# Mixture-of-experts phase: smaller expert row tiles, gate and up products sharing one PSUM bank, and a down projection that trails by two experts

A Trainium2 kernel in raw Bass, reviewed for correctness before it was run.

## The reference

~~~python
import numpy as np
import jax
import jax.numpy as jnp
def _softmax(x, axis=-1):
    return jax.nn.softmax(x, axis=axis)
def _gelu(x):
    return jax.nn.gelu(x, approximate=True)
def _silu(x):
    return jax.nn.silu(x)
def _sigmoid(x):
    return jax.nn.sigmoid(x)
def _layernorm(x, axis=-1, eps=1e-05):
    m = jnp.mean(x, axis=axis, keepdims=True)
    v = jnp.var(x, axis=axis, keepdims=True)
    return (x - m) / jnp.sqrt(v + eps)
def _scatter_add(tgt, idx, src, axis=0):
    return tgt.at[idx].add(src)
def _segment_sum(src, seg, n):
    return jax.ops.segment_sum(src, seg, n)
kernel_name = 'mk_flamingo_gated_d1_seqx_r4_68bb3c'
def setup_inputs(seed: int=0):
    np.random.seed(seed)
    _w = jnp.asarray
    def _rec_inputs():
        import jax
        import jax.numpy as jnp
        _rk = jax.random.key(seed)
        x = -0.0002928 + 1 * jax.random.normal(jax.random.fold_in(_rk, 1), (16, 112, 512), jnp.float32)
        _lenS = 112 - jax.random.randint(jax.random.fold_in(_rk, 7), (16,), 0, max(1, 112 // 4) + 1, jnp.int32)
        _lenS2 = 375 - jax.random.randint(jax.random.fold_in(_rk, 8), (16,), 0, max(1, 375 // 4) + 1, jnp.int32)
        _ctx_512P = jax.random.normal(jax.random.fold_in(_rk, 11), (16, 16, 128), jnp.float32)
        _ctx_512c = jax.random.dirichlet(jax.random.fold_in(_rk, 511), 0.3 * jnp.ones((16,), jnp.float32), (16, 375))
        _ctx_512t = jnp.einsum('bsk,bkd->bsd', _ctx_512c, _ctx_512P)
        _ctx_512t = _ctx_512t * jax.lax.rsqrt(jnp.mean(jnp.square(_ctx_512t)) + 1e-12) * 0.953939
        ctx_512 = 0.000227908 + 0.99994 * (_ctx_512t + 0.3 * jax.random.normal(jax.random.fold_in(_rk, 611), (16, 375, 128), jnp.float32))
        _g = jax.random.normal(jax.random.fold_in(_rk, 9001), (2, 1), jnp.float32)
        _g = jnp.sign(_g) * jnp.maximum(jnp.abs(_g), 1.0) + (_g == 0) * 1.0
        g_xattn = _g[0]
        g_ffn = _g[1]
        return (x, ctx_512, g_xattn, g_ffn)
    x, ctx_512, g_xattn, g_ffn = _rec_inputs()
    def _L0_xattn_setup():
        import jax, jax.numpy as jnp
        import numpy as np
        B, S, L = (2, 256, 256)
        DIM_Q, H, K, D_C, D_CQ, R = (512, 16, 128, 128, 384, 64)
        def _rope_tables(length, dim):
            inv = 1.0 / 10000.0 ** (jnp.arange(0, dim, 2, dtype=jnp.float32) / dim)
            f = jnp.arange(length, dtype=jnp.float32)[:, None] * inv[None, :]
            sin = jnp.repeat(jnp.sin(f), 2, axis=-1)
            cos = jnp.repeat(jnp.cos(f), 2, axis=-1)
            return (sin, cos)
        def _rotate_half(x):
            half = x.shape[-1] // 2
            return jnp.concatenate([-x[..., half:], x[..., :half]], axis=-1)
        def _apply_rope(x, sin, cos):
            return x * cos + _rotate_half(x) * sin
        key = jax.random.key(seed)
        ks = jax.random.split(key, 8)
        return {'hidden_q': jax.random.normal(ks[0], (B, S, DIM_Q), jnp.float32), 'kv_c': jax.random.normal(ks[1], (B, L, D_C), jnp.float32), 'Wq': jax.random.normal(ks[2], (H * K, DIM_Q), jnp.float32) / np.sqrt(DIM_Q).astype(np.float32), 'w_kc_q': jax.random.normal(ks[3], (H, K, D_CQ), jnp.float32) / np.sqrt(K).astype(np.float32), 'w_kc_kv': jax.random.normal(ks[4], (H, K, D_C), jnp.float32) / np.sqrt(K).astype(np.float32), 'W_qr': jax.random.normal(ks[5], (H, D_CQ, R), jnp.float32) / np.float32(np.sqrt(D_CQ) * np.sqrt(R)), 'W_kr': jax.random.normal(ks[6], (H, D_C, R), jnp.float32) / np.sqrt(D_C).astype(np.float32), 'Wo': jax.random.normal(ks[7], (DIM_Q, H * K), jnp.float32) / np.sqrt(H * K).astype(np.float32)}
    _L0_xattn_all = _L0_xattn_setup()
    _L0_xattn_in = {k: v for k, v in _L0_xattn_all.items() if k in ('Wq', 'w_kc_q', 'w_kc_kv', 'W_qr', 'W_kr', 'Wo')}
    del _L0_xattn_all
    def _L0_ffn_setup():
        import jax, jax.numpy as jnp
        import numpy as np
        H = 512
        E = 64
        I = 128
        SI = 128
        TOP_K = 8
        B, T = (2, 128)
        key = jax.random.key(seed)
        ks = jax.random.split(key, 8)
        s = 0.02
        return {'h': jax.random.normal(ks[0], (B, T, H), jnp.float32), 'gate_w': jax.random.normal(ks[1], (E, H), jnp.float32) * s, 'gu_w': jax.random.normal(ks[2], (E, 2 * I, H), jnp.float32) * s, 'dp_w': jax.random.normal(ks[3], (E, H, I), jnp.float32) * s, 'sh_gate_w': jax.random.normal(ks[4], (SI, H), jnp.float32) * s, 'sh_up_w': jax.random.normal(ks[5], (SI, H), jnp.float32) * s, 'sh_down_w': jax.random.normal(ks[6], (H, SI), jnp.float32) * s, 'sh_gate1_w': jax.random.normal(ks[7], (1, H), jnp.float32) * s}
    _L0_ffn_all = _L0_ffn_setup()
    _L0_ffn_in = {k: v for k, v in _L0_ffn_all.items() if k in ('gate_w', 'gu_w', 'dp_w', 'sh_gate_w', 'sh_up_w', 'sh_down_w', 'sh_gate1_w')}
    del _L0_ffn_all
    return {'x': x, 'ctx_512': ctx_512, 'g_xattn': g_xattn, 'g_ffn': g_ffn, 'L0_xattn_Wq': _L0_xattn_in['Wq'], 'L0_xattn_w_kc_q': _L0_xattn_in['w_kc_q'], 'L0_xattn_w_kc_kv': _L0_xattn_in['w_kc_kv'], 'L0_xattn_W_qr': _L0_xattn_in['W_qr'], 'L0_xattn_W_kr': _L0_xattn_in['W_kr'], 'L0_xattn_Wo': _L0_xattn_in['Wo'], 'L0_ffn_gate_w': _L0_ffn_in['gate_w'], 'L0_ffn_gu_w': _L0_ffn_in['gu_w'], 'L0_ffn_dp_w': _L0_ffn_in['dp_w'], 'L0_ffn_sh_gate_w': _L0_ffn_in['sh_gate_w'], 'L0_ffn_sh_up_w': _L0_ffn_in['sh_up_w'], 'L0_ffn_sh_down_w': _L0_ffn_in['sh_down_w'], 'L0_ffn_sh_gate1_w': _L0_ffn_in['sh_gate1_w']}
def reference(x, ctx_512, g_xattn, g_ffn, L0_xattn_Wq, L0_xattn_w_kc_q, L0_xattn_w_kc_kv, L0_xattn_W_qr, L0_xattn_W_kr, L0_xattn_Wo, L0_ffn_gate_w, L0_ffn_gu_w, L0_ffn_dp_w, L0_ffn_sh_gate_w, L0_ffn_sh_up_w, L0_ffn_sh_down_w, L0_ffn_sh_gate1_w):
    import jax
    import jax.numpy as jnp
    def _L0_xattn_ref(hidden_q, kv_c, Wq, w_kc_q, w_kc_kv, W_qr, W_kr, Wo):
        import jax, jax.numpy as jnp
        import numpy as np
        B, S, L = (2, 256, 256)
        DIM_Q, H, K, D_C, D_CQ, R = (512, 16, 128, 128, 384, 64)
        def _rope_tables(length, dim):
            inv = 1.0 / 10000.0 ** (jnp.arange(0, dim, 2, dtype=jnp.float32) / dim)
            f = jnp.arange(length, dtype=jnp.float32)[:, None] * inv[None, :]
            sin = jnp.repeat(jnp.sin(f), 2, axis=-1)
            cos = jnp.repeat(jnp.cos(f), 2, axis=-1)
            return (sin, cos)
        def _rotate_half(x):
            half = x.shape[-1] // 2
            return jnp.concatenate([-x[..., half:], x[..., :half]], axis=-1)
        def _apply_rope(x, sin, cos):
            return x * cos + _rotate_half(x) * sin
        Bv, Sv, _ = hidden_q.shape
        _, Lv, _ = kv_c.shape
        q_hk = (hidden_q @ Wq.T).reshape(Bv, Sv, H, K)
        q_big = jnp.einsum('bshk,hkq->bshq', q_hk, w_kc_q)
        sin_q, cos_q = _rope_tables(Sv, D_CQ)
        q_big = _apply_rope(q_big, sin_q[None, :, None, :], cos_q[None, :, None, :])
        sin_k, cos_k = _rope_tables(Lv, D_C)
        kv_r = _apply_rope(kv_c, sin_k[None], cos_k[None])
        q_r = jnp.einsum('bshq,hqr->bhsr', q_big, W_qr)
        k_r = jnp.einsum('bld,hdr->bhlr', kv_r, W_kr)
        scores = jnp.einsum('bhsr,bhlr->bhsl', q_r, k_r)
        attn = jax.nn.softmax(scores, axis=-1)
        ctx_c = jnp.einsum('bhsl,bld->bhsd', attn, kv_r)
        ctx_lat = jnp.einsum('bhsd,hkd->bhsk', ctx_c, w_kc_kv)
        ctx = ctx_lat.transpose(0, 2, 1, 3).reshape(Bv, Sv, H * K)
        return ctx @ Wo.T
    def _L0_ffn_ref(h, gate_w, gu_w, dp_w, sh_gate_w, sh_up_w, sh_down_w, sh_gate1_w):
        import jax, jax.numpy as jnp
        import numpy as np
        H = 512
        E = 64
        I = 128
        SI = 128
        TOP_K = 8
        B, T = (2, 128)
        Bb, Tt, Hh = h.shape
        x = h.reshape(Bb * Tt, Hh)
        N = x.shape[0]
        logits = x @ gate_w.T
        topv, topi = jax.lax.top_k(logits, TOP_K)
        rw = jax.nn.softmax(topv.astype(jnp.float32), axis=-1).astype(x.dtype)
        W = jnp.zeros((N, E), x.dtype).at[jnp.arange(N)[:, None], topi].set(rw)
        gu = jnp.einsum('nh,eih->nei', x, gu_w)
        gate, up = (gu[..., :I], gu[..., I:])
        inter = jax.nn.silu(gate) * up
        inter_w = inter * W[:, :, None]
        out = jnp.einsum('nei,ehi->nh', inter_w, dp_w)
        sh_inter = jax.nn.silu(x @ sh_gate_w.T) * (x @ sh_up_w.T)
        sh_out = sh_inter @ sh_down_w.T
        sh_g = jax.nn.sigmoid(x @ sh_gate1_w.T)
        out = out + sh_g * sh_out
        return out.reshape(Bb, Tt, Hh)
    x = x + jnp.tanh(g_xattn[0]) * _L0_xattn_ref(_layernorm(x, axis=-1), ctx_512, L0_xattn_Wq, L0_xattn_w_kc_q, L0_xattn_w_kc_kv, L0_xattn_W_qr, L0_xattn_W_kr, L0_xattn_Wo)
    x = x + jnp.tanh(g_ffn[0]) * _L0_ffn_ref(_layernorm(x, axis=-1), L0_ffn_gate_w, L0_ffn_gu_w, L0_ffn_dp_w, L0_ffn_sh_gate_w, L0_ffn_sh_up_w, L0_ffn_sh_down_w, L0_ffn_sh_gate1_w)
    return x
_drawn_inputs = setup_inputs
def setup_inputs(seed=0):
    import zlib
    import numpy as np
    out = dict(_drawn_inputs(seed))
    spreads = {}
    factors = {'L0_ffn_gate_w': 7.039,
     'L0_ffn_gu_w': 6.315,
     'L0_ffn_dp_w': 6.324,
     'L0_ffn_sh_gate_w': 4.96,
     'L0_ffn_sh_up_w': 4.904,
     'L0_ffn_sh_down_w': 4.897,
     'L0_ffn_sh_gate1_w': 8.0}
    for name, (base, spread) in spreads.items():
        noise = np.random.default_rng([zlib.crc32(name.encode()), seed]).standard_normal(out[name].shape)
        drawn = base * np.exp(spread * noise) if base else spread * noise
        out[name] = jnp.asarray(drawn.astype(out[name].dtype))
    for name, factor in factors.items():
        out[name] = (out[name] * factor).astype(out[name].dtype)
    return out
~~~

## The kernel before

This version passed the check below.

Parts that the change does not touch are left out, as marked.

~~~python
from contextlib import ExitStack
import numpy as np
import concourse.bass as bass
from concourse import mybir
F32 = mybir.dt.float32
F32R = mybir.dt.float32r
I32 = mybir.dt.int32
U32 = mybir.dt.uint32
ALU = mybir.AluOpType
ACT = mybir.ActivationFunctionType
AX_X = mybir.AxisListType.X
B, S, C = 16, 112, 512
L, D = 375, 128
H, K, Q, R = 16, 128, 384, 64
E, I, TOP = 64, 128, 8
EPS = 1e-5
P = 128
CJ = C // P
QC = 3
QW = Q // QC
QH = Q // 2
PERM = np.concatenate([np.arange(QW), QH + np.arange(QW), np.arange(QW, QH), QH + np.arange(QW, QH)])
LJ, LP = 3, L // 3
GB = 4
NG = B // GB
GT = GB * S
ROWS = H * S
RT = ROWS // P
SPAN = 2048
TR = 96
KINDS = ((4, 96, 3), (8, 92, 3), (8, 128, 2), (12, 120, 2), (16, 112, 2), (8, 104, 2), (8, 96, 2))
TILES = [(rows, n) for places, rows, n in KINDS for _ in range(places)]
CAPS = [rows * n for rows, n in TILES]
FIRST = [sum(n for _, n in TILES[:i]) for i in range(E + 1)]
CAP = max(CAPS)
ROUND = 1.5 * 2 ** 23
KY = TOP
YR = B * S * KY
def rope_tables(length, dim):
    inv = (1.0 / np.float32(10000.0) ** (np.arange(0, dim, 2, dtype=np.float32) / np.float32(dim))).astype(np.float32)
    f = (np.arange(length, dtype=np.float32)[:, None] * inv[None, :]).astype(np.float32)
    sin = np.repeat(np.sin(f), 2, axis=-1).astype(np.float32)
    cos = np.repeat(np.cos(f), 2, axis=-1).astype(np.float32)
    return sin, cos
def shape_constants():
# ... lines 46 to 54 left out
    return {
# ... lines 56 to 59 left out
        "c_expert": np.tile(np.arange(E, dtype=np.float32), (S, 1)),
        "c_token": np.ascontiguousarray(np.arange(B * S, dtype=np.int32).reshape(B, S).T),
        "c_minus_half": np.full((P, 1), -0.5, np.float32),
        "c_table": np.stack([np.tile(B * S + np.arange(SPAN, dtype=np.int32) % CAP, E).view(np.float32),
                             (YR + np.repeat(np.arange(E, dtype=np.int32), SPAN) * CAP
                              + np.tile(np.arange(SPAN, dtype=np.int32) % CAP, E)).astype(np.int32).view(np.float32),
                             np.zeros(E * SPAN, np.float32)], axis=1),
        "c_own_row": np.arange(S, dtype=np.float32)[:, None] * KY + np.arange(TOP, dtype=np.float32),
        "c_expert_entries": np.tile(np.arange(E, dtype=np.float32) * SPAN, (S, 1)),
        "c_lower_first": np.tile(-np.arange(E, dtype=np.float32) / E, (E, 1)),
        "c_lower_own": -np.arange(E, dtype=np.float32)[:, None] / E,
        "c_number": np.tile(np.arange(E, dtype=np.float32)[:, None], (1, E)),
# ... lines 72 to 75 left out
NQ = NG * H
CONTEXT_AT, FOLD_AT = 8, 2
NBK = -(-RT // 4)
TB = 4
TURN_LAG, ATTEND_LAG = 4, 2
ROPE_STEPS = ("cos", "sin left", "sin right", "add", "high", "low")
ROPE_AT = {5 + n: step for n, step in enumerate(ROPE_STEPS)}
ALL_LAGS = TURN_LAG + ATTEND_LAG + 1
HALF = GB // 2 * RT + ALL_LAGS
PASSES = [tuple(range(g * GB, (g + 1) * GB)) for g in range(NG - 1)] + [(B - 4, B - 3), (B - 2, B - 1)]
STEPS = ("norm", "turn", "router", "choose", "rank", "place", "scatter low", "scatter high")
STORE_LAG = 4
LEFT = (2, 2, 1, 0)
START = {2: (0, 12, 20, 28), 1: (0, 9, 18, 28)}
SCATTERS = {"scatter low": range(TOP // 2), "scatter high": range(TOP // 2, TOP),
            **{f"scatter {k}": range(k, k + 1) for k in range(TOP)}}
NR = 17
R_TOP, R_LEFT, R_MASK, R_CHOSEN, R_SHIFT, R_EACH, R_RANKED, R_POS, R_COUNT = 1, 3, 4, 5, 6, 7, 13, 16, 17
NF, NO, NX, NW, NV, NP = 3, 4, 8, 2, 4, 4
NE, NROW, NXE, NY, NC = 3, 12, 5, 3, 4
NG_AHEAD, NROW_AHEAD = 4, 5
CT = B * S // P
def left_over(g):
    return [*range((g + 1) * GB - LEFT[g], (g + 1) * GB)]
def slots(g, i):
    at = START[LEFT[g]][i]
    whole = {"turn": at + 2, "router": at + 4, "choose": at + 5, "rank": at + 7, "place": at + 8,
             **{f"scatter {k}": at + 9 + k for k in range(TOP)}}
    return {"stats": max(0, at - 2), "norm": max(1, at - 1), **(whole if i < GB - LEFT[g] else {})}
# ... lines 105 to 112 left out
        ({"turn": 0, "router": 1, "rank": 3}, {"turn": 2, "router": 4, "rank": 7})
    return [(step, b) for b, heads in zip(left_over(p - 1), at) for step, head in heads.items() if head == h]
LATE = {HALF + 2 + n * 3 // 2: (STEPS[n % len(STEPS)], B - GB + n // len(STEPS)) for n in range(2 * len(STEPS))}
B1, B2 = B - 2, B - 1
END = [("stats", B1), ("keep", B2), ("norm", B1), ("stats", B2), ("norm", B2), ("turn", B1), ("router", B1), ("turn", B2),
       ("choose", B1), ("rank", B1), ("router", B2), ("place", B1), ("scatter low", B1), ("scatter high", B1),
       ("choose", B2), ("rank", B2), ("place", B2), ("order", B2), ("scatter low", B2), ("scatter high", B2)]
ROPES = 7
POOL_FREE = [*range(4, 11), *range(15, 23)]
def rope_done(m):
    return ROPES * (m // QC) + (2, 4, 7)[m % QC]
def scaled_by(n):
    g, t = n // (GB * RT), n % (GB * RT) + 2
    if g == NG - 1 and HALF <= t:
        if n % 2 and t - HALF in POOL_FREE:
            return "pool"
        return ("act", "dve")[n % 2]
    return "pool"
SCALED = {}
# ... lines 132 to 153 left out
def build(nc, a, out):
    with ExitStack() as ctx:
        def kept(name, shape, dt=F32):
            return ctx.enter_context(nc.sbuf_tensor(name, shape, dt))
        def sem(name):
            return ctx.enter_context(nc.semaphore(name))
        bank = [ctx.enter_context(nc.psum_tensor(f"bank{i}", [P, 512], F32)) for i in range(8)]
        m_dram = nc.dram_tensor("m_dram", [H, QW, QC * D], F32).ap()
        wq_dram = nc.dram_tensor("wq_dram", [H, 2, P, CJ, K], F32).ap()
        wcq_dram = nc.dram_tensor("wcq_dram", [H, 2, K, Q], F32).ap()
        v_dram = nc.dram_tensor("v_dram", [H, 2, D, C], F32).ap()
        xn2_dram = nc.dram_tensor("xn2_dram", [B * S + CAP, C], F32).ap()
        table = nc.dram_tensor("table", [E * SPAN, 3], F32).ap()
        parts = nc.dram_tensor("parts", [YR + E * CAP, C], F32).ap()
        base = nc.dram_tensor("base", [B * S, C], F32).ap()
# ... lines 169 to 203 left out
        def sb(name, shape, dt=F32):
            return att_ctx.enter_context(nc.sbuf_tensor(name, shape, dt))
# ... lines 206 to 212 left out
        with ExitStack() as wo_ctx:
            wo = [wo_ctx.enter_context(nc.sbuf_tensor(f"wo{i}", [K, C], F32)) for i in range(NO)]
# ... lines 215 to 239 left out
        with ExitStack() as turn_ctx:
            def turn_sb(name, shape, dt=F32):
                return turn_ctx.enter_context(nc.sbuf_tensor(name, shape, dt))
# ... lines 243 to 248 left out
        q_t = [sb(f"q_t{p}", [D, GB, H, S], F32R) for p in "hl"]
        def q_rows(part, b, at, width):
            return q_t[part][:, b % GB, :, :].rearrange("d h s -> d (h s)")[:, at:at + width]
        att_ctx.close()
        with ExitStack() as expert_ctx:
            def expert_sb(name, shape, dt=F32):
                return expert_ctx.enter_context(nc.sbuf_tensor(name, shape, dt))
            w_gu = [expert_sb(f"w_gu{i}", [P, CJ, 2 * I]) for i in range(NE)]
            w_dp = [expert_sb(f"w_dp{i}", [I, C]) for i in range(NE)]
            w_gu_s = [[expert_sb(f"w_gu_s{i}{p}", [P, CJ, 2 * I], F32R) for p in "hl"] for i in range(2)]
            w_dp_s = [[expert_sb(f"w_dp_s{i}{p}", [I, C], F32R) for p in "hl"] for i in range(3)]
            xg_t = [[expert_sb(f"xg_t{i}{p}", [P, CJ * CAP], F32R) for p in "hl"] for i in range(2)]
            e_tanh = [expert_sb(f"e_tanh{i}", [I, CAP]) for i in range(2)]
            e_half = [expert_sb(f"e_half{i}", [I, CAP]) for i in range(2)]
            e_inner = [expert_sb(f"e_inner{i}", [I, CAP]) for i in range(2)]
            e_inner_s = [[expert_sb(f"e_inner_s{i}{p}", [I, CAP], F32R) for p in "hl"] for i in range(2)]
        p_in = [kept(f"p_in{i}", [P, KY, C]) for i in range(NC)]
        p_sum = [kept(f"p_sum{i}", [P, C]) for i in range(NC)]
        xs_t = [kept(f"xs_t{i}", [P, CJ, P]) for i in range(2)]
        sh_t = [kept(f"sh_t{i}", [P, I]) for i in range(2)]
        sh_v = [kept(f"sh_v{i}", [P, I]) for i in range(2)]
        sh_w = [kept(f"sh_w{i}", [P, I]) for i in range(2)]
        sh_wt = [kept(f"sh_wt{i}", [I, P]) for i in range(2)]
        x_g = [kept(f"x_g{i}", [P, 3, C]) for i in range(NXE)]
        y_sb = [[kept(f"y_sb{i}{t}", [P, C]) for t in range(3)] for i in range(NY)]
# ... lines 274 to 337 left out
        def wait_rows_put(eng):
            for x in range(E - NY, E):
                eng.wait_ge(s_put[x % NY], 16 * rows_put(x))
        def take(eng, name, value=1):
            eng.wait_ge(lp[name], value)
# ... lines 343 to 351 left out
        def sync(sp):
# ... lines 353 to 524 left out
            def load_expert(x):
                e = sp.value_load(order[0:1, x:x + 1], min_val=0, max_val=E - 1)
                if x >= NE:
                    sp.wait_ge(s_ws_v, 2 * (x - NE + 1))
                sp.dma_start(w_gu[x % NE][:], a["w_gu"][bass.ds(e, 1)].rearrange("one p j i -> p (one j) i"))\
                    .then_inc(s_ew[x % NE], 16)
                sp.dma_start(w_dp[x % NE][:], a["w_dp"][bass.ds(e, 1)].rearrange("one i c -> i (one c)"))\
                    .then_inc(s_ew[x % NE], 16)
            def load_rows(x):
                e = sp.value_load(order[0:1, x:x + 1], min_val=0, max_val=E - 1)
                size, n = TILES[x]
                if x >= NROW:
                    sp.wait_ge(s_put[(x - NROW) % NY], 16 * rows_put(x - NROW))
                sp.dma_start(t_rows[x % NROW][0:size, 0:n, :], table.rearrange("(e m) w -> e m w", m=SPAN)
                             [bass.ds(e, 1), 0:size * n, :].rearrange("one (p t) w -> p (one t) w", t=n))\
# ... lines 540 to 584 left out
        def tensor(pe):
            def products(out_ap, weights, moving, first, last):
                (wh, wl), (mh, ml) = weights, moving
                pe.matmul(out_ap, wh, mh, start=first, stop=False)
# ... lines 589 to 831 left out
                    n = FIRST[x] + t
                    if n >= 3:
                        pe.wait_ge(s_et_v, n - 2)
                    for j in range(CJ):
                        m = pe.transpose(bank[n % 3][:, j * size:(j + 1) * size], x_g[x % NXE][0:size, t, j * P:(j + 1) * P],
                                         ident[0:size, 0:size])
                    m.then_inc(s_et, 1)
            def inner(x):
                cap = CAPS[x]
                pe.wait_ge(s_ws_v, 2 * (x + 1))
                pe.wait_ge(s_et_v, FIRST[x + 1])
                for bk, at in ((3, 0), (4, I)):
                    if x:
                        pe.wait_ge(s_inner, 4 * (x - 1) + (1 if bk == 3 else 2))
                    for j in range(CJ):
                        m = products(bank[bk][:, 0:cap], [w[:, j, at:at + I] for w in w_gu_s[x % 2]],
                                     [t[:, j * cap:(j + 1) * cap] for t in xg_t[x % 2]], j == 0, j == CJ - 1)
                    m.then_inc(s_gate if bk == 3 else s_gu, 1)
            def down(x):
                size, tiles = TILES[x]
                pe.wait_ge(s_inner, 4 * (x + 1))
                for t in range(tiles):
                    if x and t < TILES[x - 1][1]:
                        pe.wait_ge(s_y, FIRST[x - 1] + t + 1)
                    products(bank[5 + t][0:size, :], [w[:, t * size:(t + 1) * size] for w in e_inner_s[x % 2]],
                             [w[:] for w in w_dp_s[x % 3]], True, True).then_inc(s_down, 1)
            turn(0)
            for x in range(E + 1):
                if x + 1 < E:
                    turn(x + 1)
                if x < E:
                    inner(x)
                if x >= 1:
                    down(x - 1)
            def body(eng, r, x):
                take(eng, "gather")
                for j in range(CJ):
                    m = eng.transpose(bank[0][:, j * TR:(j + 1) * TR], x_g[0][0:TR, 0, j * P:(j + 1) * P], ident[0:TR, 0:TR])
                m.then_inc(lp["turn"], 1)
                take(eng, "turned")
                for bk, at in ((2, 0), (3, I)):
                    for j in range(CJ):
                        m = eng.matmul(bank[bk][:, 0:TR], w_gu[0][:, j, at:at + I], l_xt[:, j, :],
# ... lines 875 to 877 left out
                eng.matmul(bank[6][0:TR, :], e_inner[0][:, 0:TR], w_dp[0][:], start=True, stop=True)\
                   .then_inc(lp["down"], 1)
            behind_loop(pe, body)
            def turn_base(i):
# ... lines 882 to 915 left out
        def vector(dve):
# ... lines 917 to 951 left out
            def latent(n):
                rope, half = q_rope[n % 2], QW // 2
                for c in range(QC):
# ... lines 955 to 964 left out
                    dve.tensor_tensor(rope[:, c, :].rearrange("p (b s) -> p b s", b=GB), src,
                                      cos_q[:, c, :].unsqueeze(1).to_broadcast([QW, GB, S]), ALU.mult).then_inc(s_rope, 1)
                    for at, to, size in ((0, 0, QW),) if c < 2 else ((0, half, half), (half, 0, half)):
                        table = sin_q[at:at + size, other, :].unsqueeze(1).to_broadcast([size, GB, S])
                        dve.tensor_tensor(q_sin[to:to + size, other, :].rearrange("p (b s) -> p b s", b=GB),
                                          src[at:at + size], table, ALU.mult).then_inc(s_rope, 1)
            def to_context(n):
                h = n % H
# ... lines 973 to 1026 left out
            def choose(b):
                at, lg = NR * b, bank[route_banks(b)[1]][0:S, 0:E]
                dve.wait_ge(s_token, b + 1)
                if b:
                    dve.wait_ge(s_route, at)
                dve.max(top[:], lg).then_inc(s_route, 1)
                dve.wait_ge(s_route, at + R_TOP)
                dve.max_index(top_i[:], top[:], lg).then_inc(s_route, 1)
                dve.match_replace(out=left[:], in_to_replace=top[:], in_values=lg, imm_value=-3.4028235e38)\
                   .then_inc(s_route, 1)
                dve.wait_ge(s_route, at + R_LEFT)
                dve.tensor_tensor(mask[:], left[:], lg, ALU.not_equal).then_inc(s_route, 1)
                dve.tensor_copy(pair[:, 0, :], top_i[:]).then_inc(s_route, 1)
                dve.tensor_scalar(small[:, 0:1], top[:, 0:1], -1.0, None, ALU.mult).then_inc(s_route, 1)
                dve.wait_ge(s_route, at + R_CHOSEN)
                each = [S, TOP, E]
                dve.tensor_tensor(scratch_e[:], expert[:].unsqueeze(1).to_broadcast(each),
                                  pair[:, 0, :].unsqueeze(2).to_broadcast(each), ALU.is_equal).then_inc(s_route, 1)
                dve.wait_ge(s_weigh, b + 1)
                dve.reciprocal(small[:, 2:3], small[:, 1:2]).then_inc(s_route, 1)
                dve.wait_ge(s_route, at + R_EACH + 1)
                dve.tensor_tensor(small[:, 3:4], small[:, 2:3], tanh_g[0:S, 1:2], ALU.mult).then_inc(s_route, 1)
                dve.wait_ge(s_route, at + R_EACH + 2)
                if b >= 2:
                    dve.wait_ge(s_tab[b % 2], 16 * TOP * (b // 2))
                dve.tensor_scalar(entry[b % 2][:, :, 2], pair[:, 1, :], small[:, 3:4], None, ALU.mult).then_inc(s_route, 1)
                dve.tensor_copy(entry[b % 2][:, :, 0:1].bitcast(I32).rearrange("s k one -> s (k one)"),
                                token[:, b:b + 1].to_broadcast([S, TOP])).then_inc(s_route, 1)
                dve.tensor_scalar(entry[b % 2][:, :, 1:2].bitcast(I32).rearrange("s k one -> s (k one)"), own_row[:],
                                  float(b * S * KY), None, ALU.add).then_inc(s_route, 1)
            def place(b):
                at, ranks = NR * b, bank[route_banks(b)[2]][0:S, 0:E]
                dve.wait_ge(s_rank, b + 1)
                dve.tensor_tensor(rank_sb[:], ranks, expert_entries[:], ALU.add).then_inc(s_route, 1)
                dve.wait_ge(s_route, at + R_RANKED)
                dve.tensor_tensor(scratch_e[:], scratch_e[:], rank_sb[:].unsqueeze(1).to_broadcast([S, TOP, E]), ALU.mult)\
                   .then_inc(s_route, 1)
                dve.wait_ge(s_route, at + R_RANKED + 1)
                dve.tensor_reduce(pair[:, 2, :], scratch_e[:], AX_X, ALU.add).then_inc(s_route, 1)
                dve.wait_ge(s_route, at + R_RANKED + 2)
                dve.tensor_copy(pos_i[b % 2][:], pair[:, 2, :]).then_inc(s_route, 1)
                dve.tensor_tensor(count[:], count[:], mask[:], ALU.add).then_inc(s_route, 1)
            def finish(step, b):
                if step == "keep":
# ... lines 1071 to 1085 left out
                if step == "order":
                    dve.wait_ge(s_total, 1)
                    dve.tensor_copy(total[:], bank[6][0:E, 0:E]).then_inc(s_ranked, 1)
                    dve.tensor_tensor(key_own[:], bank[6][0:E, 0:1], lower_own[:], ALU.add).then_inc(s_ranked, 1)
                    dve.tensor_tensor(key[:], bank[6][0:E, E:2 * E], lower_first[:], ALU.add).then_inc(s_ranked, 1)
                    dve.wait_ge(s_ranked, 3)
                    dve.tensor_scalar(above[:], key[:], key_own[:], 0.0, ALU.is_gt, ALU.add, accum_out=place_of[:])\
# ... lines 1093 to 1098 left out
            for part in (*kv_t[0], *kv_t[1]):
                dve.tensor_scalar(part[:, L:L + 1], ident[:, 0:1], 0.0, None, ALU.mult).then_inc(s_pad, 1)
            dve.memset(count[:], 0.0).then_inc(s_pad, 1)
            for b in range(GB):
# ... lines 1103 to 1169 left out
            dve.wait_ge(s_rounds, 1)
            dve.tensor_scalar(excess[:], excess[:], (TR - 1) / 2, 1.0 / TR, ALU.add, ALU.mult).then_inc(s_rounds, 1)
            dve.wait_ge(s_rounds, 2)
            dve.tensor_reduce(most[:, 0:1], excess[:], AX_X, ALU.max).then_inc(s_rounds, 1)
            dve.wait_ge(s_rounds, 3)
            dve.tensor_scalar(most[:, 1:2], most[:, 0:1], ROUND, -ROUND, ALU.add, ALU.add).then_inc(s_rounds, 1)
            dve.wait_ge(s_rounds, 4)
            dve.tensor_scalar(most[:, 2:3], most[:, 1:2], 0.0, None, ALU.max).then_inc(s_rounds, 1)
            dve.wait_ge(s_rounds, 5)
            dve.tensor_copy(rounds[:], most[:, 2:3]).then_inc(s_rounds, 1)
            def turn(x):
                size, tiles = TILES[x]
                high, low = (t[:, 0:CJ * CAPS[x]].rearrange("p (j t) -> p j t", j=CJ) for t in xg_t[x % 2])
                for t in range(tiles):
                    n, part = FIRST[x] + t, slice(t * size, (t + 1) * size)
                    dve.wait_ge(s_et_a, n + 1)
                    dve.tensor_tensor(low[:, :, part], bank[n % 3][:, 0:CJ * size].rearrange("p (j t) -> p j t", j=CJ),
                                      high[:, :, part], ALU.subtract).then_inc(s_et_v, 1)
            def split_expert(x):
                high, low = w_gu_s[x % 2]
                dve.wait_ge(s_ws_a, 2 * x + 1)
                dve.tensor_tensor(low[:], w_gu[x % NE][:], high[:], ALU.subtract).then_inc(s_ws_v, 1)
                high, low = w_dp_s[x % 3]
                dve.wait_ge(s_ws_a, 2 * x + 2)
                dve.tensor_tensor(low[:], w_dp[x % NE][:], high[:], ALU.subtract).then_inc(s_ws_v, 1)
            def inner(x):
                i, cap = x % 2, CAPS[x]
                high, low = (t[:, 0:cap] for t in e_inner_s[i])
                half, both = e_half[i][:, 0:cap], e_inner[i][:, 0:cap]
                dve.wait_ge(s_tanh_e, x + 1)
                dve.scalar_tensor_tensor(half, e_tanh[i][:, 0:cap], 1.0, bank[3][:, 0:cap], ALU.add, ALU.mult)\
                   .then_inc(s_inner, 1)
                dve.wait_ge(s_inner, 4 * x + 1)
                dve.wait_ge(s_gu, x + 1)
                dve.scalar_tensor_tensor(both, half, 0.5, bank[4][:, 0:cap], ALU.mult, ALU.mult).then_inc(s_inner, 1)
                dve.wait_ge(s_inner, 4 * x + 2)
                if x >= 2:
                    dve.wait_ge(s_down, FIRST[x - 1])
                dve.tensor_copy(high, both).then_inc(s_inner, 1)
                dve.wait_ge(s_inner, 4 * x + 3)
                dve.tensor_tensor(low, both, high, ALU.subtract).then_inc(s_inner, 1)
            split_expert(0)
            turn(0)
            for x in range(E + 1):
                if x + 1 < E:
                    turn(x + 1)
                    split_expert(x + 1)
                if x < E:
                    inner(x)
            def body(eng, r, x):
                take(eng, "tanh")
                eng.scalar_tensor_tensor(e_half[0][:, 0:TR], e_tanh[0][:, 0:TR], 1.0, bank[2][:, 0:TR], ALU.add,
                                         ALU.mult).then_inc(lp["half"], 1)
                take(eng, "half")
                eng.scalar_tensor_tensor(e_inner[0][:, 0:TR], e_half[0][:, 0:TR], 0.5, bank[3][:, 0:TR], ALU.mult,
                                         ALU.mult).then_inc(lp["inner"], 1)
            behind_loop(dve, body)
            def shared_product(i):
# ... lines 1228 to 1230 left out
                dve.scalar_tensor_tensor(weight[:, 1:2], weight[:, 0:1], 1.0, tanh_quarter[:], ALU.add, ALU.mult)\
                   .then_inc(s_sh_v, 1)
                dve.scalar_tensor_tensor(sh_v[i % 2][:], sh_t[i % 2][:], 1.0, gate, ALU.add, ALU.mult).then_inc(s_sh_v, 1)
                dve.wait_ge(s_sh_v, NQ + 2 * (i + 1))
                if i >= 2:
# ... lines 1236 to 1238 left out
            def add_six(i):
                k = p_in[i % NC]
                dve.wait_ge(s_p_in[i % NC], 16 * (i // NC + 1))
                dve.tensor_tensor(k[:, 0:4, :], k[:, 0:4, :], k[:, 4:8, :], ALU.add).then_inc(s_p_add, 1)
                dve.wait_ge(s_p_add, B + 2 * i + 1)
                dve.tensor_tensor(k[:, 0:2, :], k[:, 0:2, :], k[:, 2:4, :], ALU.add).then_inc(s_p_add, 1)
            def add_base(i):
                o = p_sum[i % NC]
                dve.wait_ge(s_p_pair, QC * NQ + i + 1)
                dve.wait_ge(s_sh_out, NQ + i + 1)
                dve.tensor_tensor(o[:], o[:], bank[5 + i % 3][:], ALU.add).then_inc(s_p_sum, 1)
            AHEAD = 2
            dve.tensor_scalar(tanh_quarter[:], tanh_g[:, 1:2], 0.25, None, ALU.mult).then_inc(s_pad, 1)
            dve.wait_ge(s_pad, 6)
            for i in range(-AHEAD, CT + 1):
# ... lines 1254 to 1259 left out
        def scalar(act):
            def turn_x(b):
# ... lines 1262 to 1264 left out
                act.activation(xn_t[0][:, :, b % GB, :],
                               bank[x_bank(b)][:, 0:CJ * S].rearrange("p (j s) -> p j s", j=CJ), ACT.Copy).then_inc(s_xhi, 1)
            def high_context(b):
                act.wait_ge(s_krope, 6 * b + 4)
                if b >= 2:
                    act.wait_ge(s_ctx, NBK * (b - 1))
                act.activation(kv_r[b % 2][0][:], kv_full[:], ACT.Copy).then_inc(s_krope, 1)
            def turn_context(b):
                act.wait_ge(s_kt, b + 1)
                if b >= 2:
                    act.wait_ge(s_score, RT * (b - 1))
                act.activation(kv_t[b % 2][0][:, 0:L], bank[7][:, 0:L], ACT.Copy).then_inc(s_kt_hi, 1)
            def split_wq(n):
                if n < H:
                    act.wait_ge(s_wq_ld[n % NW], 16 * (n // NW + 1))
                    if n >= 2:
                        act.wait_ge(s_qp, n - 1)
                        act.wait_ge(s_wq_st[n % 2], 32 * (n // 2))
                    act.activation(wq_s[n % 2][0][:], wq[n % NW][:], ACT.Copy).then_inc(s_wq_hi, 1)
            def split_wcq(n):
                if n < H:
                    act.wait_ge(s_wcq_ld[n % NW], 16 * (n // NW + 1))
                    if n >= 2:
                        act.wait_ge(s_ql, QC * (n - 1))
                        act.wait_ge(s_wcq_st[n % 2], 32 * (n // 2))
                    act.activation(wcq_s[n % 2][0][:], wcq[n % NW][:], ACT.Copy).then_inc(s_wcq_hi, 1)
            def project(n):
                act.wait_ge(s_qp, n + 1)
                if n >= 2:
                    act.wait_ge(s_ql, QC * (n - 1))
                act.activation(q_hk[n % 2][0][:], bank[0][:, 0:GT], ACT.Copy).then_inc(s_hk_hi, 1)
            def to_context(n):
                g, h = divmod(n, H)
# ... lines 1298 to 1336 left out
            def fold_v(h):
                act.wait_ge(s_vf, h + 1)
                if h >= 2:
                    act.wait_ge(s_v_st[h % 2], 32 * (h // 2))
                act.activation(v_w[h % 2][0][:], bank[7][:], ACT.Copy).then_inc(s_v_hi, 1)
            def finish(step, b):
                if step == "turn":
# ... lines 1344 to 1346 left out
                    act.activation(xn2_t[:], bank[route_banks(b)[0]][:, 0:CJ * S].rearrange("p (j s) -> p j s", j=CJ),
                                   ACT.Copy).then_inc(s_x2t, 1)
                if step == "choose":
                    act.wait_ge(s_route, NR * b + R_SHIFT)
# ... lines 1351 to 1355 left out
            for g in range(NG):
# ... lines 1357 to 1375 left out
                if g == 0:
                    act.wait_ge(s_late, 240)
                    act.activation(tanh_g[:], gates[:], ACT.Tanh).then_inc(s_tanh, 1)
                for t in range(GB * RT + ALL_LAGS):
                    n = g * GB * RT + t
# ... lines 1381 to 1410 left out
            def turn(x):
                size, tiles = TILES[x]
                high = xg_t[x % 2][0][:, 0:CJ * CAPS[x]].rearrange("p (j t) -> p j t", j=CJ)
                for t in range(tiles):
                    n = FIRST[x] + t
                    act.wait_ge(s_et, n + 1)
                    if x >= 2:
                        act.wait_ge(s_gu, x - 1)
                    act.activation(high[:, :, t * size:(t + 1) * size],
                                   bank[n % 3][:, 0:CJ * size].rearrange("p (j t) -> p j t", j=CJ), ACT.Copy)\
                       .then_inc(s_et_a, 1)
            def split_expert(x):
                act.wait_ge(s_ew[x % NE], 32 * (x // NE + 1))
                if x >= 2:
                    act.wait_ge(s_gu, x - 1)
                act.activation(w_gu_s[x % 2][0][:], w_gu[x % NE][:], ACT.Copy).then_inc(s_ws_a, 1)
                if x >= 3:
                    act.wait_ge(s_down, FIRST[x - 2])
                act.activation(w_dp_s[x % 3][0][:], w_dp[x % NE][:], ACT.Copy).then_inc(s_ws_a, 1)
            def inner(x):
                act.wait_ge(s_gate, x + 1)
                if x >= 2:
                    act.wait_ge(s_inner, 4 * (x - 1))
                act.activation(e_tanh[x % 2][:, 0:CAPS[x]], bank[3][:, 0:CAPS[x]], ACT.Tanh, scale=0.5).then_inc(s_tanh_e, 1)
            def down(x):
                size, tiles = TILES[x]
                if x >= NY:
                    act.wait_ge(s_put[x % NY], 16 * rows_put(x - NY))
                for t in range(tiles):
                    act.wait_ge(s_down, FIRST[x] + t + 1)
                    act.activation(y_sb[x % NY][t][0:size, :], bank[5 + t][0:size, :], ACT.Copy,
                                   scale=t_rows[x % NROW][0:size, t, 2:3]).then_inc(s_y, 1)
            split_expert(0)
            turn(0)
            for x in range(E + 1):
                if x + 1 < E:
                    turn(x + 1)
                    split_expert(x + 1)
                if x < E:
                    inner(x)
                if x >= 1:
                    down(x - 1)
            def body(eng, r, x):
                take(eng, "turn")
                eng.activation(l_xt[:], bank[0][:, 0:CJ * TR].rearrange("p (j t) -> p j t", j=CJ), ACT.Copy)\
                   .then_inc(lp["turned"], 1)
                take(eng, "gu")
                eng.activation(e_tanh[0][:, 0:TR], bank[2][:, 0:TR], ACT.Tanh, scale=0.5).then_inc(lp["tanh"], 1)
                take(eng, "down")
                eng.activation(y_sb[0][0][0:TR, :], bank[6][0:TR, :], ACT.Copy, scale=l_entry[:, 2:3]).then_inc(lp["y"], 1)
            behind_loop(act, body)
            def base_turn(i):
# ... lines 1463 to 1467 left out
            def shared_tanh(i):
                act.wait_ge(s_token, B + i + 1)
                if i >= 2:
                    act.wait_ge(s_sh_w, NQ + i - 1)
                act.activation(sh_t[i % 2][:], bank[2 + i % 2][:, 1:1 + I], ACT.Tanh, scale=0.5).then_inc(s_sh_tanh, 1)
                act.activation(shared_gate[i % 2][:, 0:1], bank[2 + i % 2][:, 0:1], ACT.Tanh, scale=0.5)\
                   .then_inc(s_sh_tanh, 1)
            def shared_turn(i):
                act.wait_ge(s_sh_tr, NQ + i + 1)
                if i >= 2:
                    act.wait_ge(s_sh_out, NQ + i - 1)
                act.activation(sh_wt[i % 2][:], bank[4][:, 0:P], ACT.Copy).then_inc(s_sh_wt, 1)
            for i in range(CT + 2):
                if i < CT:
# ... lines 1482 to 1486 left out
        def gpsimd(pool):
            def spread(st, s_bn, s_rs, b):
                pool.wait_ge(s_bn, 2 * (b + 1))
                pool.tensor_scalar(st[:, 0:1], st[:, 7:8], EPS, None, ALU.add).then_inc(s_rs, 1)
                pool.wait_ge(s_rs, 2 * b + 1)
                pool.tensor_tensor(st[:, 0:1], st[:, 0:1], minus_half[0:S, :], ALU.pow).then_inc(s_rs, 1)
# ... lines 1493 to 1497 left out
            def rope_context(b, step):
                hd = D // 2
                if step == "cos":
# ... lines 1501 to 1503 left out
                    else:
                        pool.wait_ge(s_kt, b)
                        pool.wait_ge(s_krope, 6 * b)
                    pool.tensor_tensor(kv_full[:], kv_raw[:], cos_k[:], ALU.mult).then_inc(s_krope, 1)
                if step == "sin left":
                    pool.tensor_tensor(kv_tmp[:, :, 0:hd], kv_raw[:, :, hd:D], sin_k[:, :, 0:hd], ALU.mult).then_inc(s_krope, 1)
                if step == "sin right":
                    pool.tensor_tensor(kv_tmp[:, :, hd:D], kv_raw[:, :, 0:hd], sin_k[:, :, hd:D], ALU.mult).then_inc(s_krope, 1)
                if step == "add":
                    pool.wait_ge(s_krope, 6 * b + 3)
                    pool.tensor_tensor(kv_full[:], kv_full[:], kv_tmp[:], ALU.add).then_inc(s_krope, 1)
                if step == "low":
                    high, low = kv_r[b % 2]
                    pool.wait_ge(s_krope, 6 * b + 5)
                    pool.tensor_tensor(low[:], kv_full[:], high[:], ALU.subtract).then_inc(s_krope, 1)
            def latent(n):
                o = q_rope[n % 2]
                for c in range(QC):
                    pool.wait_ge(s_rope, ROPES * n + (4, 4, 7)[c])
                    pool.tensor_tensor(o[:, c, :], o[:, c, :], q_sin[:, c, :], ALU.add).then_inc(s_radd, 1)
            def normalise(n):
                i = n % NP
# ... lines 1526 to 1585 left out
            def gather(x):
                size, tiles = TILES[x]
                pool.wait_ge(s_rows[x % NROW], 16 * (x // NROW + 1))
                if x >= NXE:
                    pool.wait_ge(s_et, FIRST[x - NXE + 1])
                for t in range(tiles):
                    pool.indirect_dma_start(x_g[x % NXE][0:size, t, :], None, xn2_dram, bass.IndirectOffsetOnAxis(
                        ap=t_rows[x % NROW][0:size, t, 0:1].bitcast(I32), axis=0)).then_inc(s_xg[x % NXE], 16)
            def put(x):
                size, tiles = TILES[x]
                for t in range(tiles):
                    pool.wait_ge(s_y, FIRST[x] + t + 1)
                    pool.indirect_dma_start(parts, bass.IndirectOffsetOnAxis(
                        ap=t_rows[x % NROW][0:size, t, 1:2].bitcast(I32), axis=0), y_sb[x % NY][t][0:size, :], None)\
                        .then_inc(s_put[x % NY], 16)
            for x in range(NG_AHEAD):
                gather(x)
            for x in range(E + 1):
                if x + NG_AHEAD < E:
                    gather(x + NG_AHEAD)
                if x >= 1:
                    put(x - 1)
            def body(eng, r, x):
                take(eng, "load", 48)
                eng.indirect_dma_start(x_g[0][0:TR, 0, :], None, xn2_dram,
                                       bass.IndirectOffsetOnAxis(ap=l_entry[:, 0:1].bitcast(I32), axis=0))\
                   .then_inc(s_loop_gather, 16)
                eng.wait_ge(s_loop_gather, (r * E + x + 1) * 16)
                eng.nop().then_inc(lp["gather"], 1)
                take(eng, "y")
                eng.indirect_dma_start(parts, bass.IndirectOffsetOnAxis(ap=l_entry[:, 1:2].bitcast(I32), axis=0),
                                       y_sb[0][0][0:TR, :], None).then_inc(s_loop_put, 16)
                eng.wait_ge(s_loop_put, (r * E + x + 1) * 16)
                eng.nop().then_inc(lp["stored"], 1)
            behind_loop(pool, body)
            for i in range(CT):
                k = p_in[i % NC]
                pool.wait_ge(s_p_add, B + 2 * (i + 1))
                if i >= NC:
                    pool.wait_ge(s_p_out[i % NC], p_out_from + 16 * (i // NC))
                pool.tensor_tensor(p_sum[i % NC][:], k[:, 0, :], k[:, 1, :], ALU.add).then_inc(s_p_pair, 1)
        block = ctx.enter_context(nc.Block())
        block.sync(sync)
# ... lines 1629 to 1654 left out
def kernel(**inputs):
# ... lines 1656 to 1659 left out
    aps = {n: nc.dram_tensor(f"in_{n}", v.shape, mybir.dt.from_np(v.dtype), kind="ExternalInput").ap()
           for n, v in arrays.items()}
    out = nc.dram_tensor("out", [B * S, C], F32, kind="ExternalOutput").ap()
# ... lines 1663 to 1666 left out
~~~

## The change

The change loosens the expert pipeline. The down projection, its evacuation and its scatter run two experts behind the gate/up products, and the down banks rotate over all row tiles instead of restarting at each expert. Two-tile experts keep gate and up in one PSUM bank at columns 0 and 256 and alternate between banks 3 and 4, so the next expert's products can start before the previous expert's activation is finished. The weight splits become separate gate/up and down steps. The tiles per expert are smaller, and rows past them are left to the existing loop of 96-row rounds.

~~~diff
--- before.py
+++ after.py
@@ -27,13 +27,14 @@
 ROWS = H * S
 RT = ROWS // P
 SPAN = 2048
 TR = 96
-KINDS = ((4, 96, 3), (8, 92, 3), (8, 128, 2), (12, 120, 2), (16, 112, 2), (8, 104, 2), (8, 96, 2))
+KINDS = ((4, 64, 3), (8, 62, 3), (8, 80, 2), (12, 78, 2),(16,70,2),(16,60,2))
 TILES = [(rows, n) for places, rows, n in KINDS for _ in range(places)]
 CAPS = [rows * n for rows, n in TILES]
 FIRST = [sum(n for _, n in TILES[:i]) for i in range(E + 1)]
 CAP = max(CAPS)
+SHARED_UP = 256
 ROUND = 1.5 * 2 ** 23
 KY = TOP
 YR = B * S * KY
 def rope_tables(length, dim):
@@ -91,8 +92,9 @@
             **{f"scatter {k}": range(k, k + 1) for k in range(TOP)}}
 NR = 17
 R_TOP, R_LEFT, R_MASK, R_CHOSEN, R_SHIFT, R_EACH, R_RANKED, R_POS, R_COUNT = 1, 3, 4, 5, 6, 7, 13, 16, 17
 NF, NO, NX, NW, NV, NP = 3, 4, 8, 2, 4, 4
+DOWN_LAG = 2
 NE, NROW, NXE, NY, NC = 3, 12, 5, 3, 4
 NG_AHEAD, NROW_AHEAD = 4, 5
 CT = B * S // P
 def left_over(g):
@@ -118,8 +120,10 @@
        ("choose", B1), ("rank", B1), ("router", B2), ("place", B1), ("scatter low", B1), ("scatter high", B1),
        ("choose", B2), ("rank", B2), ("place", B2), ("order", B2), ("scatter low", B2), ("scatter high", B2)]
 ROPES = 7
 POOL_FREE = [*range(4, 11), *range(15, 23)]
+def gate_up(x):
+    return ((3, 0), (4, 0)) if TILES[x][1] == 3 else ((3 + x % 2, 0), (3 + x % 2, SHARED_UP))
 def rope_done(m):
     return ROPES * (m // QC) + (2, 4, 7)[m % QC]
 def scaled_by(n):
     g, t = n // (GB * RT), n % (GB * RT) + 2
@@ -260,9 +264,9 @@
             xg_t = [[expert_sb(f"xg_t{i}{p}", [P, CJ * CAP], F32R) for p in "hl"] for i in range(2)]
             e_tanh = [expert_sb(f"e_tanh{i}", [I, CAP]) for i in range(2)]
             e_half = [expert_sb(f"e_half{i}", [I, CAP]) for i in range(2)]
             e_inner = [expert_sb(f"e_inner{i}", [I, CAP]) for i in range(2)]
-            e_inner_s = [[expert_sb(f"e_inner_s{i}{p}", [I, CAP], F32R) for p in "hl"] for i in range(2)]
+            e_inner_s = [[expert_sb(f"e_inner_s{i}{p}", [I, CAP], F32R) for p in "hl"] for i in range(3)]
         p_in = [kept(f"p_in{i}", [P, KY, C]) for i in range(NC)]
         p_sum = [kept(f"p_sum{i}", [P, C]) for i in range(NC)]
         xs_t = [kept(f"xs_t{i}", [P, CJ, P]) for i in range(2)]
         sh_t = [kept(f"sh_t{i}", [P, I]) for i in range(2)]
@@ -837,33 +841,37 @@
                                          ident[0:size, 0:size])
                     m.then_inc(s_et, 1)
             def inner(x):
                 cap = CAPS[x]
-                pe.wait_ge(s_ws_v, 2 * (x + 1))
+                pe.wait_ge(s_ws_v, 2 * x + 1)
                 pe.wait_ge(s_et_v, FIRST[x + 1])
-                for bk, at in ((3, 0), (4, I)):
-                    if x:
-                        pe.wait_ge(s_inner, 4 * (x - 1) + (1 if bk == 3 else 2))
+                if x and TILES[x - 1][1] == 3:
+                    pe.wait_ge(s_inner, 4 * (x - 1) + 2)
+                elif x:
+                    pe.wait_ge(s_inner, 4 * (x - 2) + 2)
+                for (bk, col), at, done in zip(gate_up(x), (0, I), (s_gate, s_gu)):
                     for j in range(CJ):
-                        m = products(bank[bk][:, 0:cap], [w[:, j, at:at + I] for w in w_gu_s[x % 2]],
+                        m = products(bank[bk][:, col:col + cap], [w[:, j, at:at + I] for w in w_gu_s[x % 2]],
                                      [t[:, j * cap:(j + 1) * cap] for t in xg_t[x % 2]], j == 0, j == CJ - 1)
-                    m.then_inc(s_gate if bk == 3 else s_gu, 1)
+                    m.then_inc(done, 1)
             def down(x):
                 size, tiles = TILES[x]
                 pe.wait_ge(s_inner, 4 * (x + 1))
+                pe.wait_ge(s_ws_v, 2 * x + 2)
                 for t in range(tiles):
-                    if x and t < TILES[x - 1][1]:
-                        pe.wait_ge(s_y, FIRST[x - 1] + t + 1)
-                    products(bank[5 + t][0:size, :], [w[:, t * size:(t + 1) * size] for w in e_inner_s[x % 2]],
+                    n = FIRST[x] + t
+                    if n >= 3:
+                        pe.wait_ge(s_y, n - 2)
+                    products(bank[5 + n % 3][0:size, :], [w[:, t * size:(t + 1) * size] for w in e_inner_s[x % 3]],
                              [w[:] for w in w_dp_s[x % 3]], True, True).then_inc(s_down, 1)
             turn(0)
-            for x in range(E + 1):
+            for x in range(E + DOWN_LAG):
                 if x + 1 < E:
                     turn(x + 1)
                 if x < E:
                     inner(x)
-                if x >= 1:
-                    down(x - 1)
+                if x >= DOWN_LAG:
+                    down(x - DOWN_LAG)
             def body(eng, r, x):
                 take(eng, "gather")
                 for j in range(CJ):
                     m = eng.transpose(bank[0][:, j * TR:(j + 1) * TR], x_g[0][0:TR, 0, j * P:(j + 1) * P], ident[0:TR, 0:TR])
@@ -1184,39 +1192,43 @@
                     n, part = FIRST[x] + t, slice(t * size, (t + 1) * size)
                     dve.wait_ge(s_et_a, n + 1)
                     dve.tensor_tensor(low[:, :, part], bank[n % 3][:, 0:CJ * size].rearrange("p (j t) -> p j t", j=CJ),
                                       high[:, :, part], ALU.subtract).then_inc(s_et_v, 1)
-            def split_expert(x):
+            def split_gate_up(x):
                 high, low = w_gu_s[x % 2]
                 dve.wait_ge(s_ws_a, 2 * x + 1)
                 dve.tensor_tensor(low[:], w_gu[x % NE][:], high[:], ALU.subtract).then_inc(s_ws_v, 1)
+            def split_down(x):
                 high, low = w_dp_s[x % 3]
                 dve.wait_ge(s_ws_a, 2 * x + 2)
                 dve.tensor_tensor(low[:], w_dp[x % NE][:], high[:], ALU.subtract).then_inc(s_ws_v, 1)
             def inner(x):
                 i, cap = x % 2, CAPS[x]
-                high, low = (t[:, 0:cap] for t in e_inner_s[i])
+                gate, up = (bank[bk][:, col:col + cap] for bk, col in gate_up(x))
+                high, low = (t[:, 0:cap] for t in e_inner_s[x % 3])
                 half, both = e_half[i][:, 0:cap], e_inner[i][:, 0:cap]
                 dve.wait_ge(s_tanh_e, x + 1)
-                dve.scalar_tensor_tensor(half, e_tanh[i][:, 0:cap], 1.0, bank[3][:, 0:cap], ALU.add, ALU.mult)\
+                dve.scalar_tensor_tensor(half, e_tanh[i][:, 0:cap], 1.0, gate, ALU.add, ALU.mult)\
                    .then_inc(s_inner, 1)
                 dve.wait_ge(s_inner, 4 * x + 1)
                 dve.wait_ge(s_gu, x + 1)
-                dve.scalar_tensor_tensor(both, half, 0.5, bank[4][:, 0:cap], ALU.mult, ALU.mult).then_inc(s_inner, 1)
+                dve.scalar_tensor_tensor(both, half, 0.5, up, ALU.mult, ALU.mult).then_inc(s_inner, 1)
                 dve.wait_ge(s_inner, 4 * x + 2)
-                if x >= 2:
-                    dve.wait_ge(s_down, FIRST[x - 1])
+                if x >= 3:
+                    dve.wait_ge(s_down, FIRST[x - 2])
                 dve.tensor_copy(high, both).then_inc(s_inner, 1)
                 dve.wait_ge(s_inner, 4 * x + 3)
                 dve.tensor_tensor(low, both, high, ALU.subtract).then_inc(s_inner, 1)
-            split_expert(0)
+            split_gate_up(0)
+            split_down(0)
             turn(0)
-            for x in range(E + 1):
+            for x in range(E):
                 if x + 1 < E:
                     turn(x + 1)
-                    split_expert(x + 1)
-                if x < E:
-                    inner(x)
+                    split_gate_up(x + 1)
+                inner(x)
+                if x + 1 < E:
+                    split_down(x + 1)
             def body(eng, r, x):
                 take(eng, "tanh")
                 eng.scalar_tensor_tensor(e_half[0][:, 0:TR], e_tanh[0][:, 0:TR], 1.0, bank[2][:, 0:TR], ALU.add,
                                          ALU.mult).then_inc(lp["half"], 1)
@@ -1418,39 +1430,45 @@
                         act.wait_ge(s_gu, x - 1)
                     act.activation(high[:, :, t * size:(t + 1) * size],
                                    bank[n % 3][:, 0:CJ * size].rearrange("p (j t) -> p j t", j=CJ), ACT.Copy)\
                        .then_inc(s_et_a, 1)
-            def split_expert(x):
+            def split_gate_up(x):
                 act.wait_ge(s_ew[x % NE], 32 * (x // NE + 1))
                 if x >= 2:
                     act.wait_ge(s_gu, x - 1)
                 act.activation(w_gu_s[x % 2][0][:], w_gu[x % NE][:], ACT.Copy).then_inc(s_ws_a, 1)
+            def split_down(x):
                 if x >= 3:
                     act.wait_ge(s_down, FIRST[x - 2])
                 act.activation(w_dp_s[x % 3][0][:], w_dp[x % NE][:], ACT.Copy).then_inc(s_ws_a, 1)
             def inner(x):
-                act.wait_ge(s_gate, x + 1)
+                act.wait_ge(s_gate if TILES[x][1] == 3 else s_gu, x + 1)
                 if x >= 2:
                     act.wait_ge(s_inner, 4 * (x - 1))
-                act.activation(e_tanh[x % 2][:, 0:CAPS[x]], bank[3][:, 0:CAPS[x]], ACT.Tanh, scale=0.5).then_inc(s_tanh_e, 1)
+                bk, col = gate_up(x)[0]
+                act.activation(e_tanh[x % 2][:, 0:CAPS[x]], bank[bk][:, col:col + CAPS[x]], ACT.Tanh, scale=0.5)\
+                   .then_inc(s_tanh_e, 1)
             def down(x):
                 size, tiles = TILES[x]
                 if x >= NY:
                     act.wait_ge(s_put[x % NY], 16 * rows_put(x - NY))
                 for t in range(tiles):
                     act.wait_ge(s_down, FIRST[x] + t + 1)
-                    act.activation(y_sb[x % NY][t][0:size, :], bank[5 + t][0:size, :], ACT.Copy,
+                    act.activation(y_sb[x % NY][t][0:size, :], bank[5 + (FIRST[x] + t) % 3][0:size, :], ACT.Copy,
                                    scale=t_rows[x % NROW][0:size, t, 2:3]).then_inc(s_y, 1)
-            split_expert(0)
+            split_gate_up(0)
+            split_down(0)
             turn(0)
-            for x in range(E + 1):
+            for x in range(E + DOWN_LAG):
                 if x + 1 < E:
                     turn(x + 1)
-                    split_expert(x + 1)
+                    split_gate_up(x + 1)
                 if x < E:
                     inner(x)
-                if x >= 1:
-                    down(x - 1)
+                if x + 1 < E:
+                    split_down(x + 1)
+                if x >= DOWN_LAG:
+                    down(x - DOWN_LAG)
             def body(eng, r, x):
                 take(eng, "turn")
                 eng.activation(l_xt[:], bank[0][:, 0:CJ * TR].rearrange("p (j t) -> p j t", j=CJ), ACT.Copy)\
                    .then_inc(lp["turned"], 1)
@@ -1599,13 +1617,13 @@
                         ap=t_rows[x % NROW][0:size, t, 1:2].bitcast(I32), axis=0), y_sb[x % NY][t][0:size, :], None)\
                         .then_inc(s_put[x % NY], 16)
             for x in range(NG_AHEAD):
                 gather(x)
-            for x in range(E + 1):
+            for x in range(E + DOWN_LAG):
                 if x + NG_AHEAD < E:
                     gather(x + NG_AHEAD)
-                if x >= 1:
-                    put(x - 1)
+                if x >= DOWN_LAG:
+                    put(x - DOWN_LAG)
             def body(eng, r, x):
                 take(eng, "load", 48)
                 eng.indirect_dma_start(x_g[0][0:TR, 0, :], None, xn2_dram,
                                        bass.IndirectOffsetOnAxis(ap=l_entry[:, 0:1].bitcast(I32), axis=0))\
~~~

## The check

The check is the build for the chip, then a run in the instruction-level simulator with its race detector on. The run must end, and the outputs must be finite and agree with the reference within bounds. The ways it can end:

A. it passes
B. a data race: two accesses to the same memory (SBUF, PSUM or DRAM) that nothing orders, a PSUM bank conflict among them
C. a semaphore race: a wait that different increments can meet, or an increment or clear that is not ordered with a wait and can change what the wait sees
D. deadlock or hang: instructions wait on each other for ever, whether the build finds the cycle, the simulator stops, or the run times out
E. NaN or inf turns up in an output or on the way
F. wrong values: finite, but they differ from the reference by more than the check allows
G. a read of memory that was never written or still holds another tile's data, or an access out of bounds
H. the build refuses the kernel: no space, an operand or instruction that the hardware rules do not allow, or a check of the builder such as low-precision accumulation
I. the chip stops the program with an error

## The review, before the run

**Sizes.** `KINDS` still has 4+8+8+12+16+16 = 64 places and 36+104 = 140 tiles. CAPS run 192, 186, 160, 156, 140, 120. Up ends at column 256+160 = 416 of 512. All widths are even.

**SBUF.** `e_inner_s` takes 3·2·192·4 = 4608 bytes per partition, as 2·2·288·4 did. The expert area shrinks from 77056 to 68608 bytes. `x_g` and `y_sb` start above the 81920 bytes of `p_in`..`sh_wt`, so they stay clear. The tensors that moved reuse bytes the expert phase already held. They are written no earlier in the semaphore chain: ACT's `turn(1)` follows `s_et`, which for n≥3 follows `s_et_v`.

**Banks 3 and 4.**
- After a three-tile expert, PE waits for `4 * (x - 1) + 2`, so both reads are done.
- Otherwise it waits for `4 * (x - 2) + 2`. x=13 uses bank 4, last read by expert 11, and waits for 46 = 4·11+2. x=14 uses bank 3, last read by expert 12, and waits for 50.
- ACT's tanh read is covered because DVE's first product waits for `s_tanh_e`.
- With a shared bank, ACT waits for `s_gu`, so it never reads while PE writes up. DVE follows ACT.
- Up's `start` clears the bank's written bits, but the gate group is complete and its data stays, as the Trainium skill's PSUM page states. The four transposes packed into one bank already rely on this.

**Banks 5–7.** Tile n uses `5 + n % 3` and waits for `s_y >= n-2`, so tile n-3 has been evacuated. ACT uses the same index.

**Split counts.** ACT and DVE both issue gu(0), down(0), gu(1), down(1), and so on. gu(x) is increment 2x+1 and down(x) is 2x+2. These match PE's two waits and the weight reload wait `2 * (x - NE + 1)`.

**Buffer reuse.**
- `w_gu_s` and `xg_t` have two slots, guarded by `s_gu >= x-1`.
- `w_dp_s` and `e_inner_s` have three slots, guarded by `s_down >= FIRST[x-2]`, so expert x-3 is done.
- `e_tanh` is guarded by `4 * (x - 1)`.
- `y_sb` is guarded by `s_put` of x-3.
- `t_rows` has 12 slots and is held until the put, with lookahead 5 and lag 2.

**Deadlock.** In trip x, ACT's `split_down(x + 1)` precedes ACT's `down(x - 2)` and needs PE's down(x-2).
- The largest `s_y` that PE's down(x-2) needs is FIRST[x-2], for the third tile. That means experts up to x-3, evacuated one trip earlier.
- DVE's inner(x) needs PE's down(x-3), from trip x-1.
- Pool's put(x-2) follows ACT's down(x-2), and that needs only put(x-5).
- No cycle appears. PE, ACT and Pool run to `E + DOWN_LAG`, so expert 63 drains.

**Overflow loop.** This deserves the least trust. Routing makes 1792·8 = 14336 entries and the tiles hold 9568, so the loop must run. The old caps summed to 15072 and may have needed no round.
- The round formula is right: an excess of 96 gives 143.5/96, rounding to 1, and 97 gives 2.
- Dummy rows stay distinct within a DMA, since 96 consecutive positions modulo 192 do not repeat. They fit `xn2_dram` and `parts`, both sized from CAP.
- The visible body is a strict chain: load, gather, turn, turned, gate/up, tanh, half, inner, down, y, stored. Bank 2 is read by ACT, then by DVE.
- PE's last `down` waits for all of `s_inner`, so banks 0–3 and `e_tanh[0]` are free.
- The entry wait in `behind_loop` and the semaphore clearing are not shown. `wait_rows_put` would cover `y_sb[0]` and `w_gu[0]`.

**Numerics.** The loop uses unsplit fp32 products, which are no worse than the high/low pairs. Each `parts` row below `YR` is written once, by a tile or by the loop.

**Operands.** Row counts 62, 70 and 78 are no longer multiples of four. Nothing visible demands that; the padding of L=375 to 376 suggests only evenness matters.

Chances: A 73%, B 6%, C 4%, D 5%, E 1%, F 5%, G 2%, H 3%, I 1%.

Forecast: A

## The result

The version passed the check.

## An earlier try

An earlier version of this change failed with a data race:

~~~text
PsumBankConflict: PSUM bank conflict (core 0): Activation READ(bank3) and the earlier PE WRITE(bank3) both use PSUM bank 3, partitions 0-31, and nothing orders them: the earlier instruction is PE instruction #5126 and engine Activation is only synchronized with PE instructions through #5114. Two engines may not access one 2048-byte PSUM bank within the same 32-partition quadrant at the same time, reads included and whether or not their bytes overlap (here partitions 0-127 on PE and 0-127 on Activation): the bank is one single-ported RAM per partition and the hardware does not arbitrate. On trn2 the NEFF runs to completion and NRT reports TRAINIUM_NC_ERROR_TYPE_PSUM_COLLISION (NRT_EXEC_COMPLETED_WITH_ERR, code 1004), a colliding read can return corrupted data and a colliding Activation or DVE write is mostly dropped; measured for every pairing of a PE write, an Activation read or write and a DVE read or write in one block, clean across quadrants and across banks. Order the two with a semaphore wait, or put them on different banks. (neuron-cc's scheduler fences such pairs, in a pass concourse does not run; Tile serializes the accesses to each PSUM bank.)
[cut]
~~~

From that version to this one:

~~~diff
--- before.py
+++ after.py
@@ -1435,19 +1435,19 @@
                 act.wait_ge(s_ew[x % NE], 32 * (x // NE + 1))
                 if x >= 2:
                     act.wait_ge(s_gu, x - 1)
                 act.activation(w_gu_s[x % 2][0][:], w_gu[x % NE][:], ACT.Copy).then_inc(s_ws_a, 1)
             def split_down(x):
                 if x >= 3:
                     act.wait_ge(s_down, FIRST[x - 2])
                 act.activation(w_dp_s[x % 3][0][:], w_dp[x % NE][:], ACT.Copy).then_inc(s_ws_a, 1)
             def inner(x):
-                act.wait_ge(s_gate, x + 1)
+                act.wait_ge(s_gate if TILES[x][1] == 3 else s_gu, x + 1)
                 if x >= 2:
                     act.wait_ge(s_inner, 4 * (x - 1))
                 bk, col = gate_up(x)[0]
                 act.activation(e_tanh[x % 2][:, 0:CAPS[x]], bank[bk][:, col:col + CAPS[x]], ACT.Tanh, scale=0.5)\
                    .then_inc(s_tanh_e, 1)
             def down(x):
                 size, tiles = TILES[x]
                 if x >= NY:
                     act.wait_ge(s_put[x % NY], 16 * rows_put(x - NY))
~~~

## Why

**Gate and up in one bank.** This place is decided by the earlier try. There ACT's `inner` opened with `act.wait_ge(s_gate, x + 1)` for every expert. `s_gate` rises on PE's last gate product, and PE goes straight on to up.

For a three-tile expert that is harmless, since `gate_up` puts up in bank 4 while ACT reads bank 3. For a two-tile expert both products lie in bank `3 + x % 2`, at columns 0 and `SHARED_UP`. The tanh could then read gate while PE was still writing up. The columns are disjoint, but the tool counts the bank and the partitions: "reads included and whether or not their bytes overlap". It reported ACT's read of bank 3 as ordered with PE only through #5114, against a write by #5126.

The cure is one line: `act.wait_ge(s_gate if TILES[x][1] == 3 else s_gu, x + 1)`. It also covers DVE. DVE's first product reads `gate` after `s_tanh_e` and has no `s_gu` wait of its own before it; ACT's `s_gu` wait now stands behind `s_tanh_e`. The printed difference between the two versions is this line alone.

**The next writer of banks 3 and 4.** Experts 0 to 11 have three tiles.
- x=12 follows a three-tile expert and waits for 4·11+2 = 46, so all of expert 11's reads of banks 3 and 4 are over.
- x=13 takes bank 4 and waits for 46 again, which is right because expert 11 read that bank last.
- x=14 takes bank 3 and waits for 50, the second product of expert 12.

Using the `4 * (x - 2) + 2` form at x=12 would have waited for 42 and left expert 11's reads unordered (not run).

**Accumulation.** Up's `start` clears the written bits of the whole bank, gate's columns included. The Trainium skill's PSUM page says that only bits are cleared, not data. All `CJ` steps of gate come before the first step of up, so no partial sum is lost. Alternating gate and up inside one `j` loop would have made gate's second step overwrite the sum of its first (not run).

**Down banks.** Tile n uses bank `5 + n % 3` on both PE and ACT, and PE waits for `s_y >= n - 2`. That is the evacuation of tile n-3, the bank's last user.

**Counts and slots.** ACT and DVE both issue the splits as gate/up, down, gate/up, down. So `2 * x + 1` in `inner` and `2 * x + 2` in `down` name the right steps. `e_inner_s` gained a third slot, which is why waiting for `FIRST[x - 2]` suffices.

**No cycle.** In trip x, ACT's `split_down(x + 1)` stands before ACT's `down(x - 2)` and waits for PE's `down(x - 2)`. PE reaches that in its own trip x, and needs at most `s_y = FIRST[x - 2]`. ACT supplied this in trip x-1. A guard of `FIRST[x - 1]` in `split_down` would, in trip x, demand PE's `down(x - 1)`, which needs tiles that ACT evacuates only after this wait: a deadlock (not run).

**Overflow.** The tiles hold 9568 of 14336 entries, so at least 4768 must go through the `TR`-row loop. The pass therefore exercises that loop on the checked inputs.

**Not settled.** `behind_loop`, `rows_put` and the rest of `products` are left out above, so their part rests on the pass. The pass covers the inputs checked, not every routing.

## On a chip

The Trainium skill's PSUM page says hardware neither stalls nor arbitrates a bank collision, so on a chip banks 3 and 4 depend entirely on the semaphore order that the race detector accepted. No run above tells how ACT's tanh or the float32r products round on a chip, or whether the smaller tiles and the longer overflow loop are faster.

## The review in hindsight

The forecast was right. The deciding step was "With a shared bank, ACT waits for `s_gu`, so it never reads while PE writes up. DVE follows ACT." The earlier try fails exactly where that wait is `s_gate`.

The bank counts at x=13 and x=14, the down-bank rotation and the deadlock trace also hold as written. The review did not count out x=12, where the layout changes from two banks to one; its general line about three-tile predecessors covers it.

One emphasis found no fault, though it was fair with `behind_loop` left out. The review named the overflow loop as the place that "deserves the least trust", while the only fault the runs show lay in the shared bank. The loop itself is not among the changed lines. It carries more rows now, while the bank sharing was a new hazard.

## What to carry to other kernels

When two results move into one PSUM bank to save space, recheck every wait that signals the first result alone. Its reader must now be ordered against the second result's writes too, here by waiting for them, because disjoint columns of one bank still conflict. Where the layout differs by case, as between three-tile and two-tile experts here, work out each wait on both sides of the switch with numbers.
